# A change to a kernel

A Trainium2 kernel in raw Bass. Each change is traced through the code before it is run; then its result is given, and at the end why.

## The inputs

From the reference program:

~~~python
kernel_name = 'mk_perceiver_d1_seqx_r8_a9fd08'
~~~

The reference program's inputs, by name, type and shape:

~~~text
x: float32 [16, 64, 128]
ctx_1024: float32 [16, 1601, 128]
mask_BxSxS2_if1: int32 [16, 64, 1601]
L0_xattn_Wq: float32 [128, 128]
L0_xattn_bq: float32 [128]
L0_xattn_Wk: float32 [128, 128]
L0_xattn_bk: float32 [128]
L0_xattn_Wv: float32 [128, 128]
L0_xattn_bv: float32 [128]
L0_xattn_Wo: float32 [128, 128]
L0_xattn_bo: float32 [128]
L0_attn_Wq: float32 [1024, 128]
L0_attn_Wk: float32 [1024, 128]
L0_attn_Wv: float32 [1024, 128]
L0_attn_Wo: float32 [128, 1024]
L0_attn_rel_bias: float32 [32, 16]
L0_ffn_router_w: float32 [128, 8]
L0_ffn_router_b: float32 [8]
L0_ffn_w1: float32 [8, 128, 512]
L0_ffn_b1: float32 [8, 512]
L0_ffn_w2: float32 [8, 512, 128]
L0_ffn_b2: float32 [8, 128]
~~~

## The kernel

This version passes the check below. Parts that the changes do not touch are left out, as marked.

~~~python
from contextlib import ExitStack
import concourse.bass as bass
from concourse import mybir
F32 = mybir.dt.float32
F32R = mybir.dt.float32r
BF16 = mybir.dt.bfloat16
I32 = mybir.dt.int32
U32 = mybir.dt.uint32
ALU = mybir.AluOpType
ACT = mybir.ActivationFunctionType
AX = mybir.AxisListType
P = 128
B, SQ, D, SK = 16, 64, 128, 1601
NH, DK = 16, 8
NG = 4
KS = 96
NT = -(-SK // P)
TAIL = SK - (NT - 1) * P
SKP = SK + SK % 2
CH = 4
CW = [512, 512, 512, TAIL]
NJ = 8
UNITS = CH * NJ
TOK = B * SQ
NTT = TOK // P
EPS = 1e-5
MASKED = -10000.0
MARK = -125.0 * 2.0 ** 60
MARK_TO_MASKED = 80.0 * 2.0 ** -60
CHUNK_STEPS = {0: (1, 3, 0), 1: (1, 3, 1), 2: (1, 3, 2), 3: (2, 0, 0), 4: (2, 0, 1), 5: (2, 0, 2),
               6: (2, 1, 0), 7: (2, 1, 1), 8: (2, 1, 2), 10: (2, 2, 0), 11: (2, 2, 1), 12: (2, 2, 2)}
UNIT_SLOTS = [2, 3, 3, 3, 3, 2, 4, 4, 4, 4, 0, 0, 0]
UNIT_AT = [sum(UNIT_SLOTS[:t]) for t in range(NT)]
MAX_SLOT = 10
RELOC = 2 * 6 * 16
def tile_rows(t):
    return P if t < NT - 1 else TAIL
def cross_attention(nc, io, keep):
    ou, xall, cst, ones = keep.ou, keep.x, keep.constants, keep.ones
    ctxb, ctail, mraw = keep.context, keep.tail, keep.mask_raw
    with ExitStack() as ctx:
        def sb(name, shape, dt=F32):
            return ctx.enter_context(nc.sbuf_tensor(name, shape, dt))
        def sem(name):
            return ctx.enter_context(nc.semaphore(name))
        kst = [sb(f"key_stack{i}", [KS + 2, NG, SKP], F32R) for i in range(2)]
        vx = sb("values", [P, 2, NT, 2 * P])
        st_hi = sb("keys_hi", [P, SK], F32R)
        st_lo = sb("keys_lo", [P, SK], F32R)
        ctxT = sb("context_T", [P, 2, 512])
        probs = sb("probs", [P, 2, 1024])
        q1 = [sb(f"q_pass1_{i}", [KS, 1024], F32R) for i in range(2)]
        q2 = [sb(f"q_pass2_{i}", [KS + 2, 1024], F32R) for i in range(2)]
        qr = sb("q_roles", [P, NG, TOK])
        a1 = [sb(f"mark_pass1_{i}", [P, SK], BF16) for i in range(2)]
        a2 = [sb(f"mark_pass2_{i}", [SQ, SK], BF16) for i in range(2)]
        sjunk = sb("masked_scores_junk", [P, 2, 512], BF16)
        mx = sb("chunk_max", [P, 2, NJ, CH])
        mxr = sb("row_max", [P, NJ])
        asum = sb("mark_sum", [P, 2])
        flr = sb("max_floor", [P, 2])
        negm = sb("neg_max", [P, NJ])
        mh = sb("neg_max_hi_lo", [P, 2 * NJ])
        mrow = sb("neg_max_rows", [2 * NJ, 2, P])
        flag = sb("any_masked", [1, 2], I32)
        xn = sb("x_normed", [P, NTT, D])
        ajunk = xn[:, :, :].rearrange("p t d -> p (t d)").bitcast(BF16)[:, 0:SK]
        xnT = sb("x_normed_T", [P, TOK])
        bst = sb("ln_stats", [P, NTT, 6])
# ... lines 70 to 82 left out
        s2 = [ctx.enter_context(nc.psum_tensor(f"scores{i}", [P, 1024], F32)) for i in range(2)]
        s1 = [ctx.enter_context(nc.psum_tensor(f"scores_rows{i}", [P, 512], F32)) for i in range(2)]
        po = ctx.enter_context(nc.psum_tensor("out_acc", [P, 512], F32))
        pc = ctx.enter_context(nc.psum_tensor("chunk", [P, 512], F32))
        const_landed = sem("const_landed")
        x_landed = sem("x_landed")
        w_landed = sem("w_landed")
        kvw_landed = sem("kvw_landed")
        ctx_landed = [sem(f"ctx_landed{i}") for i in range(2)]
        mask_landed = sem("mask_landed")
        mark_ready = sem("mark_ready")
        mark2_ready = sem("mark2_ready")
        q1_ready = sem("q1_ready")
        q2_ready = sem("q2_ready")
        reloc_landed = [sem(f"reloc_landed{i}") for i in range(2)]
        negmax_landed = sem("negmax_landed")
        tp_ready = sem("tp_ready")
        ctxT_copied = sem("ctxT_copied")
        kproj_ready = sem("kproj_ready")
        khi_ready = sem("khi_ready")
        klo_ready = sem("klo_ready")
        vproj_ready = sem("vproj_ready")
        v_copied = sem("v_copied")
        unit_ready = sem("unit_ready")
        unit_done = sem("unit_done")
        marksum_ready = sem("marksum_ready")
        max_chain = sem("max_chain")
        negmax_ready = sem("negmax_ready")
        negmax_rows = sem("negmax_rows")
        negmax_copied = sem("negmax_copied")
        scores_ready = sem("scores_ready")
        exp_done = sem("exp_done")
        pv_done = sem("pv_done")
# ... lines 116 to 132 left out
        def one(ap, b):
            return ap[b] if isinstance(b, int) else ap[bass.ds(b, 1)].squeeze(0)
        @block.sync
        def _(sp):
            sp.dma_start(xall[:, :, :], io["x"].rearrange("b s d -> (b s) d").rearrange("(t p) d -> p t d", p=P)).then_inc(x_landed, 16)
            sp.dma_start(cst[:, :], io["constants"]).then_inc(const_landed, 16)
            def load_ctx(b, par):
                src = one(io["ctx"], b)
                if not (isinstance(b, int) and b < 2):
                    sp.wait_ge(tp_ready, CH * (b - 1))
                sp.dma_start(ctxb[:, par, :, :, :].rearrange("p c j d -> p c (j d)"),
                             src[0:3 * 512, :].rearrange("(c p j) d -> p c (j d)", p=P, j=4)).then_inc(ctx_landed[par], 16)
                sp.dma_start(ctail[:, par, :], src[3 * 512:SK, :]).then_inc(ctx_landed[par], 16)
            def load_mask(b):
                if not (isinstance(b, int) and b < 1):
                    sp.wait_ge(mark_ready, b)
                for r in range(2):
                    sp.dma_start(mraw[SQ * r:SQ * r + SQ, :], one(io["mask"], b)).then_inc(mask_landed, 16)
            def relocate(b, par, half, roles=(0, 1, 2)):
                sp.wait_ge(klo_ready, CH * b + 2 * (half + 1))
                lo, hi = (0, 1024) if half == 0 else (1024, SK)
                if half == 0 and not (isinstance(b, int) and b < 2):
                    sp.wait_ge(scores_ready, NT * (b - 2) + 8)
                for role in roles:
                    src = (st_hi, st_lo, st_hi)[role]
                    for g in range(NG):
                        sp.dma_start(kst[par][32 * role:32 * role + 32, g, lo:hi].bitcast(F32),
                                     src[32 * g:32 * g + 32, lo:hi].bitcast(F32)).then_inc(reloc_landed[half], 16)
            def send_negmax(b, par):
                sp.wait_ge(negmax_copied, b + 1)
                sp.wait_ge(q2_ready, b + 1)
                for r in range(2):
                    sp.dma_start(q2[par][KS + r:KS + r + 1, :].rearrange("p (k c) -> p k c", c=P).bitcast(F32),
                                 mrow[NJ * r:NJ * r + NJ, par, :]).then_inc(negmax_landed, 16)
            load_ctx(0, 0)
            sp.dma_start(wk[:, :], io["Wk"]).then_inc(kvw_landed, 16)
            sp.dma_start(wv[:, :], io["Wv"]).then_inc(kvw_landed, 16)
            sp.dma_start(bk[:, :], io["bk"].rearrange("(p a) -> p a", a=1)).then_inc(kvw_landed, 16)
            sp.dma_start(wq[:, :], io["Wq"]).then_inc(w_landed, 16)
            with nc.allow_non_contiguous_dma(reason="a bias of 128 values"):
                for r in range(3):
                    sp.dma_start(bqr[32 * r:32 * r + 32, :], io["bq"].rearrange("(g c) -> c g", c=32)).then_inc(w_landed, 16)
            load_mask(0)
            load_ctx(1, 1)
            relocate(0, 0, 0)
            relocate(0, 0, 1)
            load_mask(1)
            relocate(1, 1, 0, (0, 1))
            send_negmax(0, 0)
            relocate(1, 1, 0, (2,))
            def batch(b, par, chunks, pass1):
                if chunks:
                    load_ctx(b + 2, par)
                    load_mask(b + 2)
                if pass1:
                    relocate(b + 1, 1 - par, 1)
                if chunks:
                    relocate(b + 2, par, 0, (0, 1))
                if pass1:
                    send_negmax(b + 1, 1 - par)
                if chunks:
                    relocate(b + 2, par, 0, (2,))
            with sp.Fori(0, B // 2 - 1) as i:
                batch(2 * i, 0, True, True)
                batch(2 * i + 1, 1, True, True)
            batch(B - 2, 0, False, True)
            sp.wait_ge(tp_ready, CH * B)
            keep.weights.load(sp, io)
            sp.wait_ge(mark_ready, B)
            keep.weights.load_rest(sp, io)
        @block.gpsimd
        def _(pool):
            for k in range(2):
                pool.memset(kst[k][KS:KS + 2, :, :].bitcast(F32), 1.0).then_inc(ones_ready, 1)
            pool.wait_ge(ones_ready, 2)
            pool.memset(vx[:, 1, :, :], 0.0).then_inc(ones_ready, 1)
            pool.wait_ge(ones_ready, 3)
            for k in range(2):
                pool.memset(kst[k][0:KS, :, SK:SKP].bitcast(F32), 0.0).then_inc(ones_ready, 1)
            pool.memset(vx[:, 1, :, :].rearrange("p t (h e) -> p (t h) e", e=16)[:, :, DK:DK + 1], 1.0).then_inc(init_done, 1)
            pool.wait_ge(ones_ready, 5)
            def spread(dst, b, ready):
                out = dst[0:KS, :].rearrange("p (g h q) -> p g h q", g=NG, h=4)
                for h in range(4):
                    op = pool.tensor_tensor(out[:, :, h, :], qr[0:KS, :, b * SQ:(b + 1) * SQ] if isinstance(b, int)
                                            else qr[0:KS, :, bass.ds(b * SQ, SQ)],
                                            bd[:, h:h + 1].unsqueeze(1).to_broadcast([KS, NG, SQ]), ALU.mult)
                op.then_inc(ready, 1)
            def marks(b, par):
                if not (isinstance(b, int) and b < 2):
                    pool.wait_ge(unit_done, UNITS * (b - 1))
                pool.wait_ge(mask_landed, 32 * (b + 1))
                pool.sem_inc(pool_passed, 1)
                pool.tensor_scalar(a1[par][:, :], mraw[:, :], 0, MARK, ALU.is_le, ALU.mult).then_inc(mark_ready, 1)
            def marks2(b, par):
                pool.wait_ge(mark_ready, b + 1)
                pool.sem_inc(pool_passed, 1)
                pool.tensor_copy(a2[par][:, :], a1[par][0:SQ, :]).then_inc(mark2_ready, 1)
            marks(0, 0)
            pool.wait_ge(const_landed, 16)
            pool.wait_ge(qr_ready, NG)
            spread(q1[0], 0, q1_ready)
            spread(q2[0], 0, q2_ready)
            marks2(0, 0)
            spread(q1[1], 1, q1_ready)
            marks(1, 1)
            spread(q2[1], 1, q2_ready)
            marks2(1, 1)
            def batch(b, par):
                pool.wait_ge(unit_ready, UNITS * (b + 1))
                pool.sem_inc(pool_passed, 1)
                spread(q1[par], b + 2, q1_ready)
                marks(b + 2, par)
                pool.wait_ge(scores_ready, NT * (b + 1))
                pool.sem_inc(pool_passed, 1)
                spread(q2[par], b + 2, q2_ready)
                marks2(b + 2, par)
            with pool.Fori(0, B // 2 - 1) as i:
                batch(2 * i, 0)
                batch(2 * i + 1, 1)
        @block.scalar
        def _(act):
# ... lines 255 to 259 left out
            def chunk_copy(b, par, c, step, pc=pc):
                q = CH * b + c
                w = CW[c]
                if step == 0:
                    act.wait_ge(tp_ready, q + 1)
                    if c < 3:
                        nc.scalar.activation(ctxT[:, c % 2, :].rearrange("d (p j) -> d j p", j=4),
                                             pc[:, :].rearrange("d (j p) -> d j p", j=4), ACT.Copy).then_inc(ctxT_copied, 1)
                    else:
                        nc.scalar.activation(ctxT[:, c % 2, 0:w], pc[:, 0:w], ACT.Copy).then_inc(ctxT_copied, 1)
                elif step == 1:
                    act.wait_ge(kproj_ready, q + 1)
                    if not (isinstance(b, int) and b < 1):
                        act.wait_ge(reloc_landed[c // 2], RELOC * b)
                    nc.scalar.activation(st_hi[:, 512 * c:512 * c + w], pc[:, 0:w], ACT.Identity, bias=bk[:, 0:1]).then_inc(khi_ready, 1)
                else:
                    act.wait_ge(vproj_ready, q + 1)
                    if not (isinstance(b, int) and b < 2):
                        act.wait_ge(pv_done, NT * (b - 2) + min(4 * c + 3, NT - 1) + 3)
                    n = 4 if c < 3 else 1
                    r = P if c < 3 else TAIL
                    nc.scalar.activation(vx[0:r, par, 4 * c:4 * c + n, :].rearrange("p t (h e) -> p t h e", e=16)[:, :, :, 0:DK],
                                         pc[0:r, 0:n * P].rearrange("p (t h d) -> p t h d", t=n, d=DK), ACT.Copy).then_inc(v_copied, 1)
            def exp(b, par, t):
                s = NT * b + t
                k = (NT * par + t) % 2
                r = tile_rows(t)
                act.wait_ge(scores_ready, s + 1)
                act.wait_ge(pv_done, s + 1)
                nc.scalar.activation(probs[0:r, k, :], s2[k][0:r, :], ACT.Exp).then_inc(exp_done, 1)
            def mark_sum(b, par):
                act.wait_ge(mark_ready, b + 1)
                nc.scalar.activation(ajunk[:, :], a1[par][:, :], ACT.Identity, accum_out=asum[:, par:par + 1]).then_inc(marksum_ready, 1)
            def query_hi(g):
                act.wait_ge(qp_ready, g + 1)
                nc.scalar.activation(qr[0:KS, g, :].bitcast(F32R), s2[(g + 1) % 2][0:KS, :], ACT.Identity,
                                     bias=bqr[:, g:g + 1]).then_inc(qhi_ready, 1)
# ... lines 297 to 299 left out
            for c in (0, 2):
                for k in (c, c + 1):
                    chunk_copy(0, 0, k, 0, (pc, po)[k % 2])
                if c == 2:
                    query_hi(0)
                    query_hi(1)
                for step in (1, 2):
                    for k in (c, c + 1):
                        chunk_copy(0, 0, k, step, (pc, po)[k % 2])
            query_hi(2)
            query_hi(3)
            act.wait_ge(xnT_ready, 1)
            mark_sum(0, 0)
            for c in range(3):
                for step in range(3):
                    chunk_copy(1, 1, c, step)
            def batch(b, par, chunks, pass1):
                for t in range(NT):
                    ahead, c, step = CHUNK_STEPS.get(t - 1, (9, 0, 0))
                    if (ahead == 1 and pass1) or (ahead == 2 and chunks):
                        chunk_copy(b + ahead, (par + ahead) % 2, c, step)
                    exp(b, par, t)
                    if t == 3 and pass1:
                        mark_sum(b + 1, 1 - par)
                if chunks:
                    ahead, c, step = CHUNK_STEPS[NT - 1]
                    chunk_copy(b + ahead, par, c, step)
            with act.Fori(0, B // 2 - 1) as i:
                batch(2 * i, 0, True, True)
                batch(2 * i + 1, 1, True, True)
            batch(B - 2, 0, False, True)
            batch(B - 1, 1, False, False)
        @block.tensor
        def _(pe):
            def turn_tokens():
                for n in range(NTT):
                    pe.wait_ge(xn_ready, n + 1)
                    last = nc.tensor.transpose(s2[0][:, P * n:P * n + P], xn[:, n, :], ident)
                last.then_inc(xnT_ready, 1)
            def query(g):
                pe.wait_ge(xnT_copied, 1)
                if g >= 2:
                    pe.wait_ge(qr_ready, g - 1)
                for n in range(2):
                    last = nc.tensor.matmul(s2[(g + 1) % 2][0:KS, 512 * n:512 * n + 512], wqr[:, g, :, :].rearrange("p r c -> p (r c)"),
                                            xnT[:, 512 * n:512 * n + 512], start=True, stop=True)
                last.then_inc(qp_ready, 1)
            def chunk(b, par, c, step, pc=pc):
                q = CH * b + c
                w = CW[c]
                if step == 0:
                    if c == 0:
                        pe.wait_ge(ctx_landed[par], 16 * (b - par) + 32)
                    if not isinstance(b, int) or b > 0:
                        pe.wait_ge(v_copied, q)
                    elif c >= 2:
                        pe.wait_ge(v_copied, c - 1)
                    for j in range(4 if c < 3 else 1):
                        last = (nc.tensor.transpose(pc[:, P * j:P * j + P], ctxb[:, par, c, j, :], ident) if c < 3 else
                                nc.tensor.transpose(pc[:, 0:TAIL], ctail[:, par, :], ident[0:TAIL, 0:TAIL]))
                    last.then_inc(tp_ready, 1)
                elif step == 1:
                    pe.wait_ge(ctxT_copied, q + 1)
                    nc.tensor.matmul(pc[:, 0:w], wk[:, :], ctxT[:, c % 2, 0:w], start=True, stop=True).then_inc(kproj_ready, 1)
                else:
                    pe.wait_ge(klo_ready, q + 1)
                    for j in range(4 if c < 3 else 1):
                        r = P if c < 3 else TAIL
                        last = nc.tensor.matmul(pc[0:r, P * j:P * j + P], ctxT[:, c % 2, P * j:P * j + r], wv[:, :], start=True, stop=True)
                    last.then_inc(vproj_ready, 1)
            def unit(b, par, k):
                c, j = divmod(k, NJ)
                u = UNITS * b + k
                if k == 0:
                    pe.wait_ge(q1_ready, b + 1)
                if k in (0, 2 * NJ):
                    pe.wait_ge(reloc_landed[c // 2], RELOC * (b + 1))
                if not (isinstance(b, int) and u < 2):
                    pe.wait_ge(unit_done, u - 1)
                w = CW[c] + CW[c] % 2
                nc.tensor.matmul(s1[k % 2][:, 0:w], q1[par][0:KS, P * j:P * j + P],
                                 kst[par][0:KS, j // 2, 512 * c:512 * c + w], start=True, stop=True).then_inc(unit_ready, 1)
            def max_rows(b, par):
                pe.wait_ge(negmax_ready, b + 1)
                nc.tensor.transpose(s1[0][0:2 * NJ, 0:P], mh[:, :], ident)
                nc.tensor.matmul(s1[0][0:1, P:P + 1], asum[:, par:par + 1], ones[:, :], start=True, stop=True).then_inc(negmax_rows, 1)
            def score_rows(par, t, p0, p1, first):
                k = (NT * par + t) % 2
                r = tile_rows(t)
                for g in range(NG):
                    last = nc.tensor.matmul(s2[k][0:r, 256 * g:256 * g + 256], kst[par][p0:p1, g, P * t:P * t + r],
                                            q2[par][p0:p1, 256 * g:256 * g + 256], start=first and g % 2 == 0, stop=True,
                                            skip_group_check=True)
                return last
            def mark_scores(par, t):
                k = (NT * par + t) % 2
                r = tile_rows(t)
                for f in range(3):
                    for n in range(2):
                        nc.tensor.matmul(s2[k][0:r, 512 * n:512 * n + 512], a2[par][:, P * t:P * t + r],
                                         mrhs[:, f, :, :].rearrange("p h q -> p (h q)"), start=False, stop=True, skip_group_check=True)
            def scores(b, par, t, masked):
                if t == 0:
                    pe.wait_ge(negmax_landed, 32 * (b + 1))
                pe.wait_ge(exp_done, NT * b + t + 1)
                with pe.If(masked > 0):
                    score_rows(par, t, 0, KS, True)
                    mark_scores(par, t)
                    score_rows(par, t, KS, KS + 2, False).then_inc(scores_ready, 1)
                with pe.Else():
                    score_rows(par, t, 0, KS + 2, True).then_inc(scores_ready, 1)
            def pv(b, par, t, half):
                s = NT * b + t
                k = (NT * par + t) % 2
                r = tile_rows(t)
                if half == 0:
                    pe.wait_ge(exp_done, s + 3)
                    if t == 0:
                        pe.wait_ge(out_bank_free, b + 1)
                for c in range(4):
                    j = 4 * half + c
                    last = nc.tensor.matmul(po[32 * c:32 * c + 32, P * half:P * half + P], vx[0:r, par, t, 32 * j:32 * j + 32],
                                            probs[0:r, k, P * j:P * j + P], start=(t == 0 and half == 0), stop=(t == NT - 1), skip_group_check=True)
                if half == 1:
                    last.then_inc(pv_done, 1)
            pe.wait_ge(const_landed, 16)
# ... lines 426 to 430 left out
            for c in (0, 2):
                for k in (c, c + 1):
                    chunk(0, 0, k, 0, (pc, po)[k % 2])
                if c == 2:
                    query(0)
                    query(1)
                for step in (1, 2):
                    for k in (c, c + 1):
                        chunk(0, 0, k, step, (pc, po)[k % 2])
                if c == 0:
                    turn_tokens()
            query(2)
            query(3)
            for n in range(9):
                chunk(1, 1, n // 3, n % 3)
                for k in range(4 * n, min(4 * n + 4, UNITS)):
                    unit(0, 0, k)
            max_rows(0, 0)
            def batch(b, par, chunks, pass1):
                pe.wait_ge(negmax_copied, b + 1)
                pe.wait_ge(mark2_ready, b + 1)
                pe.sem_inc(pe_passed, 1)
                masked = pe.value_load(flag[0:1, par:par + 1], min_val=0, max_val=1)
                for t in range(NT):
                    scores(b, par, t, masked)
                    fill = list(range(UNIT_AT[t], UNIT_AT[t] + UNIT_SLOTS[t])) if pass1 else []
                    for half in range(2):
                        if fill:
                            unit(b + 1, 1 - par, fill.pop(0))
                        if t > 0:
                            pv(b, par, t - 1, half)
                    if len(fill) > 1:
                        unit(b + 1, 1 - par, fill.pop(0))
                    ahead, c, step = CHUNK_STEPS.get(t, (9, 0, 0))
                    if (ahead == 1 and pass1) or (ahead == 2 and chunks):
                        chunk(b + ahead, (par + ahead) % 2, c, step)
                    for k in fill:
                        unit(b + 1, 1 - par, k)
                    if t == MAX_SLOT and pass1:
                        max_rows(b + 1, 1 - par)
                pv(b, par, NT - 1, 0)
                pv(b, par, NT - 1, 1)
            with pe.Fori(0, B // 2 - 1) as i:
                batch(2 * i, 0, True, True)
                batch(2 * i + 1, 1, True, True)
            batch(B - 2, 0, False, True)
            batch(B - 1, 1, False, False)
        @block.vector
        def _(dve):
            seq = [0]
            def link(op):
                seq[0] += 1
                op.then_inc(dve_seq, 1)
                dve.wait_ge(dve_seq, seq[0])
# ... lines 485 to 507 left out
            dve.wait_ge(const_landed, 16)
            for f, w in enumerate((1.0, -1.0, MARK_TO_MASKED)):
                nc.vector.tensor_scalar(mrhs[:, f, :, :], ident[0:SQ, 0:SQ].unsqueeze(1).to_broadcast([SQ, 8, SQ]), w, None, ALU.mult)
            def query_lo(g):
                dve.wait_ge(qhi_ready, g + 1)
                nc.vector.scalar_tensor_tensor(out=qr[64:96, g, :], in0=s2[(g + 1) % 2][64:96, :], scalar=bqr[64:96, g:g + 1],
                                               in1=qr[64:96, g, :], op0=ALU.add, op1=ALU.subtract).then_inc(qr_ready, 1)
            def key_lo(b, c, pc=pc):
                q = CH * b + c
                w = CW[c]
                dve.wait_ge(khi_ready, q + 1)
                nc.vector.scalar_tensor_tensor(out=st_lo[:, 512 * c:512 * c + w], in0=pc[:, 0:w], scalar=bk[:, 0:1],
                                               in1=st_hi[:, 512 * c:512 * c + w].bitcast(F32), op0=ALU.add,
                                               op1=ALU.subtract).then_inc(klo_ready, 1)
            def unit(b, par, k):
                c, j = divmod(k, NJ)
                if k == 0:
                    dve.wait_ge(mark_ready, b + 1)
                dve.wait_ge(unit_ready, UNITS * b + k + 1)
                dve.sem_inc(dve_passed, 1)
                nc.vector.tensor_tensor_reduce(out=sjunk[:, k % 2, 0:CW[c]], in0=s1[k % 2][:, 0:CW[c]], in1=a1[par][:, 512 * c:512 * c + CW[c]],
                                               scale=1.0, scalar=-3.0e38, op0=ALU.add, op1=ALU.max,
                                               accum_out=mx[:, par, j, c:c + 1]).then_inc(unit_done, 1)
            def find_max(b, par):
                n = 5 * b
                def then(op, k):
                    op.then_inc(max_chain, 1)
                    dve.wait_ge(max_chain, n + k)
                dve.wait_ge(marksum_ready, b + 1)
                nc.vector.tensor_scalar(flr[:, 0:1], asum[:, par:par + 1], 0.0, -3.0e38, ALU.is_equal, ALU.mult).then_inc(max_chain, 1)
                dve.wait_ge(unit_done, UNITS * (b + 1))
                nc.vector.tensor_reduce(mxr[:, :], mx[:, par, :, :], axis=AX.X, op=ALU.max).then_inc(max_chain, 1)
                dve.wait_ge(max_chain, n + 2)
                then(nc.vector.tensor_scalar(flr[:, 1:2], flr[:, 0:1], MASKED, None, ALU.add), 3)
                then(nc.vector.tensor_scalar(negm[:, :], mxr[:, :], flr[:, 1:2], -1.0, ALU.max, ALU.mult), 4)
                then(nc.vector.tensor_copy(mh[:, 0:NJ].bitcast(F32R), negm[:, :]), 5)
                nc.vector.tensor_tensor(mh[:, NJ:2 * NJ].bitcast(F32R), negm[:, :], mh[:, 0:NJ], ALU.subtract).then_inc(negmax_ready, 1)
            def copy_max(b, par):
                dve.wait_ge(negmax_rows, b + 1)
                nc.vector.tensor_copy(mrow[:, par, :], s1[0][0:2 * NJ, 0:P])
                nc.vector.tensor_scalar(flag[0:1, par:par + 1], s1[0][0:1, P:P + 1], 0.0, None, ALU.is_lt).then_inc(negmax_copied, 1)
            key_lo(0, 0, pc)
            key_lo(0, 1, po)
            dve.wait_ge(xnT_ready, 1)
            nc.vector.tensor_copy(xnT[:, :], s2[0][:, :]).then_inc(xnT_copied, 1)
            query_lo(0)
            query_lo(1)
            key_lo(0, 2, pc)
            key_lo(0, 3, po)
            query_lo(2)
            query_lo(3)
            for n in range(9):
                if n % 3 == 2:
                    key_lo(1, n // 3)
                for k in range(4 * n, min(4 * n + 4, UNITS)):
                    unit(0, 0, k)
            find_max(0, 0)
            copy_max(0, 0)
            def batch(pair, par, chunks, pass1):
                b = 2 * pair + par
                for t in range(NT):
                    fill = list(range(UNIT_AT[t], UNIT_AT[t] + UNIT_SLOTS[t])) if pass1 else []
                    if fill:
                        unit(b + 1, 1 - par, fill.pop(0))
                    ahead, c, step = CHUNK_STEPS.get(t - 1, (9, 0, 0))
                    if step == 1 and ((ahead == 1 and pass1) or (ahead == 2 and chunks)):
                        key_lo(b + ahead, c)
                    for k in fill:
                        unit(b + 1, 1 - par, k)
                    if t == MAX_SLOT - 1 and pass1:
                        find_max(b + 1, 1 - par)
                    if t == MAX_SLOT + 1 and pass1:
                        copy_max(b + 1, 1 - par)
                dve.wait_ge(pv_done, NT * (b + 1) + 2)
                nc.vector.tensor_copy(ou[:, pair, :, par, :] if isinstance(b, int) else ou[:, bass.ds(pair, 1), :, par, :].squeeze(1),
                                      po[:, 0:2 * P].rearrange("p (k q) -> p k q", q=SQ)).then_inc(out_bank_free, 1)
            with dve.Fori(0, B // 2 - 1) as i:
                batch(i, 0, True, True)
                batch(i, 1, True, True)
            batch(B // 2 - 1, 0, False, True)
            batch(B // 2 - 1, 1, False, False)
KVH, DH = 4, 64
GA = 4
NE, NHID = 8, 512
HC = NHID // P
NBKT = 32
FAR = -1.0e30
def self_attention(nc, io, keep):
# ... lines 596 to 598 left out
    with ExitStack() as ctx:
        def sb(name, shape, dt=F32):
            return ctx.enter_context(nc.sbuf_tensor(name, shape, dt))
        def sem(name):
            return ctx.enter_context(nc.semaphore(name))
# ... lines 604 to 630 left out
        wide = [ctx.enter_context(nc.psum_tensor(f"bank_pair{i}", [P, 1024], F32)) for i in range(2)]
        ps = [None] * 4 + [ctx.enter_context(nc.psum_tensor(f"bank{i}", [P, 512], F32)) for i in range(4, 8)]
        def half_bank(k):
            return wide[k // 2][:, 512 * (k % 2):512 * (k % 2) + 512]
        dve_seq = sem("attn_dve_seq")
        pool_seq = sem("attn_pool_seq")
# ... lines 637 to 674 left out
        def _(sp):
            sp.wait_ge(rel_copied, 1)
            for h in range(KVH):
                row = rel[h:h + 1, :]
                sp.dma_start(bias_rev[:, h, :], bass.AP(row.tensor, row.offset, [row.ap[0], [1, SQ], [1, SQ]])).then_inc(rev_landed, 16)
# ... lines 680 to 696 left out
        def _(act):
            for m in range(NTT // 2):
# ... lines 699 to 704 left out
                if m == 2:
                    act.wait_ge(wT_ready, 1)
                    for k in range(4):
                        op = nc.scalar.activation(wT[:, k, :], (wide[0][:, 0:256], wide[0][:, 256:512], wide[0][:, 512:768], wide[0][:, 768:1024])[k],
                                                  ACT.Copy, scale=0.25 if k in (1, 2) else 1.0)
                    op.then_inc(wT_copied, 1)
            for th in range(2):
# ... lines 712 to 726 left out
        def _(pe):
            pe.wait_ge(rbm_ready, 1)
            nc.tensor.matmul(ps[7][0:KVH, 0:2 * SQ - 1], rbm[:, :], weights.onehot, start=True, stop=True).then_inc(rel_ready, 1)
            def turn(m):
                if m >= 2:
                    pe.wait_ge(o_normed, m - 1)
                for n in range(2):
                    for k in range(4):
                        last = nc.tensor.transpose(wide[m % 2][:, 512 * n + P * k:512 * n + P * k + P],
                                                   ou[:, 2 * m + n, k, :, :].rearrange("p b q -> p (b q)"), ident)
                last.then_inc(o_turned, 1)
            def turn_back(m):
                pe.wait_ge(o_normed, m + 1)
                if m >= 2:
                    pe.wait_ge(oT_copied, m - 1)
                for n in range(2):
                    last = nc.tensor.transpose(ps[4 + m % 2][:, P * n:P * n + P], on[:, 2 * m + n, :], ident)
                last.then_inc(oT_ready, 1)
            def project(m):
                pe.wait_ge(oT_copied, m + 1)
                if m == 0:
                    pe.wait_ge(weights.landed, 16 * weights.count)
                if m == 1:
                    pe.wait_ge(rel_copied, 1)
                if m >= 2:
                    pe.wait_ge(x1_ready, m - 1)
                for n in range(2):
                    last = nc.tensor.matmul(ps[6 + m % 2][:, P * n:P * n + P], oT[:, m % 2, n, :], weights.out1, start=True, stop=True)
                last.then_inc(y1_ready, 1)
            def turn_tokens(hf):
                for n in range(4):
                    pe.wait_ge(xn_ready, 4 * hf + n + 1)
                    last = nc.tensor.transpose(half_bank(2 + hf)[:, P * n:P * n + P], xn[:, 4 * hf + n, :], ident)
                last.then_inc(xnT_ready, 1)
# ... lines 761 to 783 left out
            def project_tokens(th):
                pe.wait_ge(xnT_copied, th + 1)
                for k in range(4):
                    if th == 0 and k == 1:
                        pe.wait_ge(far_set, 2)
                    if th == 0 and k == 2:
                        pe.wait_ge(x1_ready, NTT // 2)
                    if th == 1:
# ... lines 792 to 804 left out
            def scores(n):
                pe.wait_ge(proj_copied, 4 + 2 * (n % 2) + 2 if n < 2 else 8)
                if n == 0:
                    pe.wait_ge(proj_copied, 8)
                if n >= 2:
                    pe.wait_ge(s_biased, n - 1)
                for h in range(KVH):
                    r = DH * (h % 2)
                    last = nc.tensor.matmul(ps[4 + 2 * (n % 2) + h % 2][:, P * (h // 2):P * (h // 2) + P], qT[r:r + DH, h // 2, P * n:P * n + P],
                                            kT[r:r + DH, h // 2, P * n:P * n + P], start=True, stop=True)
                last.then_inc(s_ready, 1)
            def turn_probs(n):
                pe.wait_ge(p_ready, n + 1)
                if n >= 2:
                    pe.wait_ge(pT_copied, n - 1)
                elif n == 0:
                    pe.wait_ge(v_copied, NTT // 2)
                for h in range(KVH):
                    last = nc.tensor.transpose(half_bank(n % 2)[:, P * h:P * h + P], pn[:, n % 2, h, :], ident)
                last.then_inc(pT_ready, 1)
            def attend(n):
                pe.wait_ge(pT_copied, n + 1)
                if n >= 2:
                    pe.wait_ge(keep.x2_ready, n - 1)
                for h in range(KVH):
                    r = DH * (h % 2)
                    last = nc.tensor.matmul(half_bank(2 + n % 2)[r:r + DH, P * (h // 2):P * (h // 2) + P], va[:, n, DH * h:DH * h + DH],
                                            prT[:, n % 2, P * h:P * h + P], start=True, stop=True, skip_group_check=True)
                last.then_inc(ao_ready, 1)
            def project_out(n):
                pe.wait_ge(ao_copied, n + 1)
                for h in range(2):
                    last = nc.tensor.matmul(half_bank(2 + n % 2)[:, 256:256 + P], aoT[:, n % 2, P * h:P * h + P], wT[:, 3, P * h:P * h + P],
                                            start=(h == 0), stop=(h == 1), skip_group_check=True)
                last.then_inc(y2_ready, 1)
# ... lines 840 to 851 left out
            def link(op):
                seq[0] += 1
                op.then_inc(dve_seq, 1)
                dve.wait_ge(dve_seq, seq[0])
# ... lines 856 to 876 left out
            def residual(m):
                dve.wait_ge(y1_ready, m + 1)
                if m == 0:
                    dve.wait_ge(bo_added, 1)
                nc.vector.tensor_tensor(x[:, 2 * m:2 * m + 2, :], x[:, 2 * m:2 * m + 2, :],
                                        ps[6 + m % 2][:, 0:2 * P].rearrange("p (n d) -> p n d", n=2), ALU.add).then_inc(x1_ready, 1)
            def statistics(hf):
                dve.wait_ge(x1_ready, 2 * hf + 2)
                for n in range(4 * hf, 4 * hf + 4):
                    last = nc.vector.bn_stats(bst[:, n, :], x[:, n, :])
                link(last)
                for n in range(4 * hf, 4 * hf + 4):
                    last = nc.vector.bn_aggr(bag[:, n, :], bst[:, n, :])
                last.then_inc(var_ready, 1)
            def norm(hf):
                dve.wait_ge(std_ready, hf + 1)
                h = 4 * hf
                link(nc.vector.reciprocal(rstd[:, h:h + 4], rstd[:, h:h + 4]))
                for n in range(h, h + 4):
                    nc.vector.tensor_scalar(xn[:, n, :], x[:, n, :], bag[:, n, 0:1], rstd[:, n:n + 1], ALU.subtract, ALU.mult).then_inc(xn_ready, 1)
# ... lines 897 to 917 left out
            def copy_values(m):
                dve.wait_ge(v_ready, m + 1)
                nc.vector.tensor_copy(va[:, 2 * m:2 * m + 2, :].rearrange("p n c -> p (n c)"), half_bank(m % 2)).then_inc(v_copied, 1)
# ... lines 921 to 945 left out
def experts(nc, io, keep):
# ... lines 947 to 949 left out
    with ExitStack() as ctx:
        def sb(name, shape, dt=F32):
            return ctx.enter_context(nc.sbuf_tensor(name, shape, dt))
        def sem(name):
            return ctx.enter_context(nc.semaphore(name))
# ... lines 955 to 977 left out
        ps = [ctx.enter_context(nc.psum_tensor(f"moe_bank{i}", [P, 512], F32)) for i in range(8)]
# ... lines 979 to 1005 left out
        def _(sp):
            def load(e, par):
                w1_d, w2_d = (io[k][e] if isinstance(e, int) else io[k][bass.ds(e, 1)].squeeze(0) for k in ("w1", "w2"))
                if not isinstance(e, int):
                    sp.wait_ge(h_ready, 8 * (e - 1))
                sp.dma_start(w1[:, par, :], w1_d).then_inc(w1_landed[par], 16)
                if not isinstance(e, int):
                    sp.wait_ge(y_ready, 2 * (e - 1))
                sp.dma_start(w2[:, par, :, :], w2_d.rearrange("(c p) n -> p c n", p=P)).then_inc(w2_landed[par], 16)
# ... lines 1015 to 1029 left out
        def _(pool):
            pool.iota(iota[:, :], pattern=[[1, NE]], base=0, channel_multiplier=0,
                      allow_small_or_imprecise_dtypes=True).then_inc(iota_ready, 1)
        @block.scalar
        def _(act):
# ... lines 1035 to 1041 left out
            def relu(e, par):
                for k in range(8):
                    c, th = divmod(k, 2)
                    col = b1[:, HC * e + c:HC * e + c + 1] if isinstance(e, int) else b1[:, bass.ds(HC * e + c, 1)]
                    if k == 0 and not (isinstance(e, int) and e < 2):
                        act.wait_ge(y_ready, 2 * (e - 1))
                    act.wait_ge(h_ready, 8 * e + k + 1)
                    act.sem_inc(act_passed, 1)
                    nc.scalar.activation(hT[:, par, c, 512 * th:512 * th + 512], ps[k % 4][:, :], ACT.Relu, bias=col).then_inc(h_copied, 1)
# ... lines 1051 to 1056 left out
        def _(pe):
# ... lines 1058 to 1067 left out
            def hidden(e, par):
                pe.wait_ge(w1_landed[par], 8 * (e - par) + 16)
                for k in range(8):
                    c, th = divmod(k, 2)
                    if not (isinstance(e, int) and 8 * e + k < 4):
                        pe.wait_ge(h_copied, 8 * e + k - 3)
                    nc.tensor.matmul(ps[k % 4][:, :], w1[:, par, P * c:P * c + P], xnT[:, 512 * th:512 * th + 512], start=True, stop=True).then_inc(h_ready, 1)
            def combine(e, par):
                pe.wait_ge(w2_landed[par], 8 * (e - par) + 16)
                pe.wait_ge(h_copied, 8 * e + 8)
                for g in range(2):
                    if not (isinstance(e, int) and e == 0):
                        pe.wait_ge(y_added, 2 * e + g)
                    for n in range(4 * g, 4 * g + 4):
                        for c in range(HC):
                            last = nc.tensor.matmul(ps[6 + g][:, P * (n % 4):P * (n % 4) + P], hT[:, par, c, P * n:P * n + P],
                                                    w2[:, par, c, :], start=(c == 0), stop=(c == HC - 1))
                    last.then_inc(y_ready, 1)
# ... lines 1086 to 1104 left out
        def _(dve):
            seq = [0]
            def link(op):
                seq[0] += 1
                op.then_inc(dve_seq, 1)
                dve.wait_ge(dve_seq, seq[0])
# ... lines 1111 to 1157 left out
            def add(e):
                for g in range(2):
                    dve.wait_ge(y_ready, 2 * e + g + 1)
                    if not (isinstance(e, int) and e == 0):
                        dve.wait_ge(y_added, 2 * e + g)
                    for n in range(4 * g, 4 * g + 4):
                        col = gate[:, n, e:e + 1] if isinstance(e, int) else gate[:, n, bass.ds(e, 1)]
                        op = nc.vector.scalar_tensor_tensor(out=x[:, n, :], in0=ps[6 + g][:, P * (n % 4):P * (n % 4) + P], scalar=col,
                                                            in1=x[:, n, :], op0=ALU.mult, op1=ALU.add)
                    op.then_inc(y_added, 1)
# ... lines 1168 to 1172 left out
class AttentionWeights:
# ... lines 1174 to 1186 left out
    def load(self, sp, io):
        for k, name in enumerate(("aWq", "aWk", "aWv")):
            sp.dma_start(self.qkv[:, k, :, :].rearrange("r g (h m) -> r (g h) m", h=2),
                         io[name].rearrange("(b r) m -> r b m", r=P)).then_inc(self.landed, 16)
        sp.dma_start(self.onehot, io["bucket_onehot"]).then_inc(self.landed, 16)
    def load_rest(self, sp, io):
        sp.dma_start(self.o.rearrange("p g c -> p (g c)"), io["aWo"]).then_inc(self.landed, 16)
        sp.dma_start(self.out1, io["Wo"]).then_inc(self.landed, 16)
        sp.dma_start(self.bv, io["bv"].unsqueeze(0).to_broadcast([P, P])).then_inc(self.landed, 16)
        sp.dma_start(self.bo, io["bo"].unsqueeze(0).to_broadcast([P, P])).then_inc(self.landed, 16)
        sp.dma_start(self.flip, io["flip"]).then_inc(self.landed, 16)
        sp.dma_start(self.rel_bias, io["rel_bias"]).then_inc(self.landed, 16)
def perceiver_program(nc, io):
    keep = Kept()
    with ExitStack() as ctx:
        def sb(name, shape, dt=F32):
            return ctx.enter_context(nc.sbuf_tensor(name, shape, dt))
# ... lines 1204 to 1208 left out
        keep.tail = sb("context_tail", [TAIL, 2, D])
        keep.mask_raw = sb("mask_raw", [P, SK], I32)
        keep.x2_ready = ctx.enter_context(nc.semaphore("x2_ready"))
        keep.weights = AttentionWeights(keep.context, keep.tail, keep.mask_raw, ctx.enter_context(nc.semaphore("attn_w_landed")))
# ... lines 1213 to 1224 left out
    half, exact = NBKT // 2, NBKT // 4
# ... lines 1226 to 1232 left out
_INS = {"x": "x", "ctx_1024": "ctx", "mask_BxSxS2_if1": "mask", "L0_xattn_Wq": "Wq", "L0_xattn_bq": "bq",
# ... lines 1234 to 1237 left out
def kernel(**inputs):
# ... lines 1239 to 1243 left out
    for name, short in _INS.items():
        arrays[f"in_{name}"] = a = _np.ascontiguousarray(inputs[name])
        io[short] = nc.dram_tensor(f"in_{name}", a.shape, mybir.dt.from_np(a.dtype), kind="ExternalInput").ap()
    for name, a in shape_constants().items():
        arrays[f"shape_{name}"] = a
        io[name] = nc.dram_tensor(f"shape_{name}", a.shape, mybir.dt.from_np(a.dtype), kind="ExternalInput").ap()
    io["out"] = nc.dram_tensor("out", (B, SQ, D), F32, kind="ExternalOutput").ap()
# ... lines 1251 to 1254 left out
~~~

## The check

Each version is built for the chip and then run in the instruction-level simulator with its race detector on. The run must end, and the outputs must be finite and agree with the reference within bounds. A version can fail by a data race, a semaphore race, a deadlock, NaN or inf, wrong values, a read of memory that it has not written, or a refusal by the build. The simulator fills memory that was never written with NaN and refuses most reads of bytes that still belong to an earlier tile. The race detector takes semaphore waits and drains, with what follows from them, as order. Queue order serves between TensorE's matmuls and transposes, except in the row-tile case below; on another engine it does not order a compute instruction's write after an earlier compute instruction's read, whatever the distance. It also counts as data races, when nothing orders them, two engines on one PSUM bank and 32-partition quadrant, reads included; two matmuls from different row tiles of one tiling mode into one bank and quadrant; and two Pool instructions in which different Q7 cores both read or both write the same 16 partitions, the cores being counted from each operand's start partition. A wait on an engine's compute instruction covers its earlier compute instructions. Most reads of SBUF or PSUM bytes last written under another tensor's name are refused, padding included.

## Change 1, to the kernel above

~~~diff
--- before.py
+++ after.py
@@ -29,10 +29,18 @@
 MARK_TO_MASKED = 80.0 * 2.0 ** -60
 CHUNK_STEPS = {0: (1, 3, 0), 1: (1, 3, 1), 2: (1, 3, 2), 3: (2, 0, 0), 4: (2, 0, 1), 5: (2, 0, 2),
                6: (2, 1, 0), 7: (2, 1, 1), 8: (2, 1, 2), 10: (2, 2, 0), 11: (2, 2, 1), 12: (2, 2, 2)}
-UNIT_SLOTS = [2, 3, 3, 3, 3, 2, 4, 4, 4, 4, 0, 0, 0]
-UNIT_AT = [sum(UNIT_SLOTS[:t]) for t in range(NT)]
-MAX_SLOT = 10
-RELOC = 2 * 6 * 16
+UNIT_SLOTS = [1, 2, 1, 2, 1, 1, 3, 5, 8]
+AHEAD_SLOTS = [2, 2, 2, 2]
+MAX_SLOT = 9
+PART = [0, 1, 2, 2]
+RELOC = 12 * 16
+def slot_units(t, pass1, chunks):
+    n = len(UNIT_SLOTS)
+    if t < n:
+        first = NJ + sum(UNIT_SLOTS[:t])
+        return [(1, first + k) for k in range(UNIT_SLOTS[t])] if pass1 else []
+    first = sum(AHEAD_SLOTS[:t - n])
+    return [(2, first + k) for k in range(AHEAD_SLOTS[t - n])] if chunks else []
 def tile_rows(t):
     return P if t < NT - 1 else TAIL
 def cross_attention(nc, io, keep):
@@ -94,7 +102,7 @@
         mark2_ready = sem("mark2_ready")
         q1_ready = sem("q1_ready")
         q2_ready = sem("q2_ready")
-        reloc_landed = [sem(f"reloc_landed{i}") for i in range(2)]
+        reloc_landed = [sem(f"reloc_landed{i}") for i in range(3)]
         negmax_landed = sem("negmax_landed")
         tp_ready = sem("tp_ready")
         ctxT_copied = sem("ctxT_copied")
@@ -148,16 +156,16 @@
                     sp.wait_ge(mark_ready, b)
                 for r in range(2):
                     sp.dma_start(mraw[SQ * r:SQ * r + SQ, :], one(io["mask"], b)).then_inc(mask_landed, 16)
-            def relocate(b, par, half, roles=(0, 1, 2)):
-                sp.wait_ge(klo_ready, CH * b + 2 * (half + 1))
-                lo, hi = (0, 1024) if half == 0 else (1024, SK)
-                if half == 0 and not (isinstance(b, int) and b < 2):
-                    sp.wait_ge(scores_ready, NT * (b - 2) + 8)
-                for role in roles:
-                    src = (st_hi, st_lo, st_hi)[role]
+            def relocate(b, par, part):
+                chunks = [c for c in range(CH) if PART[c] == part]
+                sp.wait_ge(klo_ready, CH * b + chunks[-1] + 1)
+                if part < 2 and not (isinstance(b, int) and b < 2):
+                    sp.wait_ge(scores_ready, NT * (b - 2) + 4 * part + 4)
+                cols = slice(512 * chunks[0], 512 * chunks[-1] + CW[chunks[-1]])
+                for role, src in enumerate((st_hi, st_lo, st_hi)):
                     for g in range(NG):
-                        sp.dma_start(kst[par][32 * role:32 * role + 32, g, lo:hi].bitcast(F32),
-                                     src[32 * g:32 * g + 32, lo:hi].bitcast(F32)).then_inc(reloc_landed[half], 16)
+                        sp.dma_start(kst[par][32 * role:32 * role + 32, g, cols].bitcast(F32),
+                                     src[32 * g:32 * g + 32, cols].bitcast(F32)).then_inc(reloc_landed[part], 16)
             def send_negmax(b, par):
                 sp.wait_ge(negmax_copied, b + 1)
                 sp.wait_ge(q2_ready, b + 1)
@@ -177,21 +185,21 @@
             relocate(0, 0, 0)
             relocate(0, 0, 1)
             load_mask(1)
-            relocate(1, 1, 0, (0, 1))
+            relocate(0, 0, 2)
+            relocate(1, 1, 0)
+            relocate(1, 1, 1)
             send_negmax(0, 0)
-            relocate(1, 1, 0, (2,))
             def batch(b, par, chunks, pass1):
                 if chunks:
                     load_ctx(b + 2, par)
                     load_mask(b + 2)
                 if pass1:
-                    relocate(b + 1, 1 - par, 1)
+                    relocate(b + 1, 1 - par, 2)
                 if chunks:
-                    relocate(b + 2, par, 0, (0, 1))
+                    relocate(b + 2, par, 0)
+                    relocate(b + 2, par, 1)
                 if pass1:
                     send_negmax(b + 1, 1 - par)
-                if chunks:
-                    relocate(b + 2, par, 0, (2,))
             with sp.Fori(0, B // 2 - 1) as i:
                 batch(2 * i, 0, True, True)
                 batch(2 * i + 1, 1, True, True)
@@ -229,13 +237,13 @@
                 pool.sem_inc(pool_passed, 1)
                 pool.tensor_copy(a2[par][:, :], a1[par][0:SQ, :]).then_inc(mark2_ready, 1)
             marks(0, 0)
+            marks2(0, 0)
+            marks(1, 1)
             pool.wait_ge(const_landed, 16)
             pool.wait_ge(qr_ready, NG)
             spread(q1[0], 0, q1_ready)
             spread(q2[0], 0, q2_ready)
-            marks2(0, 0)
             spread(q1[1], 1, q1_ready)
-            marks(1, 1)
             spread(q2[1], 1, q2_ready)
             marks2(1, 1)
             def batch(b, par):
@@ -270,7 +278,7 @@
                 elif step == 1:
                     act.wait_ge(kproj_ready, q + 1)
                     if not (isinstance(b, int) and b < 1):
-                        act.wait_ge(reloc_landed[c // 2], RELOC * b)
+                        act.wait_ge(reloc_landed[PART[c]], RELOC * b)
                     nc.scalar.activation(st_hi[:, 512 * c:512 * c + w], pc[:, 0:w], ACT.Identity, bias=bk[:, 0:1]).then_inc(khi_ready, 1)
                 else:
                     act.wait_ge(vproj_ready, q + 1)
@@ -372,15 +380,19 @@
                 u = UNITS * b + k
                 if k == 0:
                     pe.wait_ge(q1_ready, b + 1)
-                if k in (0, 2 * NJ):
-                    pe.wait_ge(reloc_landed[c // 2], RELOC * (b + 1))
+                if j == 0:
+                    pe.wait_ge(reloc_landed[PART[c]], RELOC * (b + 1))
+                if k == (0 if isinstance(b, int) else AHEAD_SLOTS[0]) and not (isinstance(b, int) and b == 0):
+                    pe.wait_ge(negmax_copied, b)
                 if not (isinstance(b, int) and u < 2):
                     pe.wait_ge(unit_done, u - 1)
                 w = CW[c] + CW[c] % 2
                 nc.tensor.matmul(s1[k % 2][:, 0:w], q1[par][0:KS, P * j:P * j + P],
                                  kst[par][0:KS, j // 2, 512 * c:512 * c + w], start=True, stop=True).then_inc(unit_ready, 1)
-            def max_rows(b, par):
+            def max_rows(b, par, ahead):
                 pe.wait_ge(negmax_ready, b + 1)
+                if ahead:
+                    pe.wait_ge(unit_done, UNITS * (b + 1) + AHEAD_SLOTS[0] - 1)
                 nc.tensor.transpose(s1[0][0:2 * NJ, 0:P], mh[:, :], ident)
                 nc.tensor.matmul(s1[0][0:1, P:P + 1], asum[:, par:par + 1], ones[:, :], start=True, stop=True).then_inc(negmax_rows, 1)
             def score_rows(par, t, p0, p1, first):
@@ -445,7 +457,9 @@
                 chunk(1, 1, n // 3, n % 3)
                 for k in range(4 * n, min(4 * n + 4, UNITS)):
                     unit(0, 0, k)
-            max_rows(0, 0)
+            max_rows(0, 0, False)
+            for k in range(NJ):
+                unit(1, 1, k)
             def batch(b, par, chunks, pass1):
                 pe.wait_ge(negmax_copied, b + 1)
                 pe.wait_ge(mark2_ready, b + 1)
@@ -453,21 +467,20 @@
                 masked = pe.value_load(flag[0:1, par:par + 1], min_val=0, max_val=1)
                 for t in range(NT):
                     scores(b, par, t, masked)
-                    fill = list(range(UNIT_AT[t], UNIT_AT[t] + UNIT_SLOTS[t])) if pass1 else []
+                    fill = slot_units(t, pass1, chunks)
                     for half in range(2):
                         if fill:
-                            unit(b + 1, 1 - par, fill.pop(0))
+                            ahead, k = fill.pop(0)
+                            unit(b + ahead, (par + ahead) % 2, k)
                         if t > 0:
                             pv(b, par, t - 1, half)
-                    if len(fill) > 1:
-                        unit(b + 1, 1 - par, fill.pop(0))
+                    for ahead, k in fill:
+                        unit(b + ahead, (par + ahead) % 2, k)
                     ahead, c, step = CHUNK_STEPS.get(t, (9, 0, 0))
                     if (ahead == 1 and pass1) or (ahead == 2 and chunks):
                         chunk(b + ahead, (par + ahead) % 2, c, step)
-                    for k in fill:
-                        unit(b + 1, 1 - par, k)
                     if t == MAX_SLOT and pass1:
-                        max_rows(b + 1, 1 - par)
+                        max_rows(b + 1, 1 - par, chunks)
                 pv(b, par, NT - 1, 0)
                 pv(b, par, NT - 1, 1)
             with pe.Fori(0, B // 2 - 1) as i:
@@ -563,21 +576,23 @@
                     unit(0, 0, k)
             find_max(0, 0)
             copy_max(0, 0)
+            for k in range(NJ):
+                unit(1, 1, k)
+            def lower_keys(b, t, chunks, pass1):
+                ahead, c, step = CHUNK_STEPS.get(t - 1, (9, 0, 0))
+                if step == 1 and ((ahead == 1 and pass1) or (ahead == 2 and chunks)):
+                    key_lo(b + ahead, c)
             def batch(pair, par, chunks, pass1):
                 b = 2 * pair + par
                 for t in range(NT):
-                    fill = list(range(UNIT_AT[t], UNIT_AT[t] + UNIT_SLOTS[t])) if pass1 else []
-                    if fill:
-                        unit(b + 1, 1 - par, fill.pop(0))
-                    ahead, c, step = CHUNK_STEPS.get(t - 1, (9, 0, 0))
-                    if step == 1 and ((ahead == 1 and pass1) or (ahead == 2 and chunks)):
-                        key_lo(b + ahead, c)
-                    for k in fill:
-                        unit(b + 1, 1 - par, k)
+                    if t == MAX_SLOT + 1 and pass1:
+                        copy_max(b + 1, 1 - par)
+                    for n, (ahead, k) in enumerate(slot_units(t, pass1, chunks)):
+                        if n == 1:
+                            lower_keys(b, t, chunks, pass1)
+                        unit(b + ahead, (par + ahead) % 2, k)
                     if t == MAX_SLOT - 1 and pass1:
                         find_max(b + 1, 1 - par)
-                    if t == MAX_SLOT + 1 and pass1:
-                        copy_max(b + 1, 1 - par)
                 dve.wait_ge(pv_done, NT * (b + 1) + 2)
                 nc.vector.tensor_copy(ou[:, pair, :, par, :] if isinstance(b, int) else ou[:, bass.ds(pair, 1), :, par, :].squeeze(1),
                                       po[:, 0:2 * P].rearrange("p (k q) -> p k q", q=SQ)).then_inc(out_bank_free, 1)
~~~

### Trace

1. The diff, hunk by hunk.
- Constants: `UNIT_SLOTS` gets 9 entries, `AHEAD_SLOTS` has 4, `PART = [0, 1, 2, 2]`, `RELOC = 192`, and `slot_units` is new.
- `reloc_landed`: 2 semaphores become 3.
- `relocate`: copies per part (chunk 0, chunk 1, chunks 2 and 3), still writing `kst` from `st_hi`/`st_lo`.
- Sync prologue and batch: new order of relocations around `send_negmax`.
- Pool prologue: `marks2(0, 0)` and `marks(1, 1)` move ahead of the spreads.
- ACT `chunk_copy` step 1: waits on `reloc_landed[PART[c]]`.
- PE `unit`: reloc wait at each `j == 0`, plus a `negmax_copied` wait. `max_rows` gains a `unit_done` wait.
- PE prologue: units 0 to 7 of batch 1. PE batch: uses `slot_units`, and chunks follow all units.
- DVE prologue: the same 8 units. DVE batch: `copy_max` moves to the slot start, and `key_lo` goes through `lower_keys` inside the unit loop.

2. Unit counts. `UNIT_SLOTS` sums to 1+2+1+2+1+1+3+5+8 = 24, starting at unit NJ = 8, so units 8 to 31 of batch b+1 fall in slots 0 to 8. `AHEAD_SLOTS` sums to 8, so units 0 to 7 of batch b+2 fall in slots 9 to 12. With prologue units 0 to 7 of batch 1, each batch gets 32. PE and DVE both iterate `slot_units` in the same order. `find_max` comes at t = 8 after unit 31, and `max_rows` at t = 9. The counts agree.

3. Relocation counts. A part issues 3 roles x 4 groups = 12 DMAs, each +16, so 192 = `RELOC`. Can a later part's increments satisfy an earlier wait? PE waits for 192 on `reloc_landed[0]` at unit(0,0,0), before it issues chunk(1,1,0,1). `relocate(1, 1, 0)` waits for `klo_ready` >= 5, which needs that projection. So the wait has passed before new increments begin. Part 1 is similar: unit 8 is issued in n = 2, before chunk(1,1,1,1), on which klo 6 depends. Part 2 is incremented only by `relocate(0, 0, 2)` until batch 0. Closed for the prologue.

4. Pool reorder: does `marks(1, 1)` ahead of the spreads block something it needs? It waits for `mask_landed` 64. The second `load_mask` follows `relocate(0, 0, 1)`, which waits for klo 2. The DVE's `key_lo(0, 0, pc)` and `key_lo(0, 1, po)` are issued before any `query_lo`, and the printed lines on their way wait for nothing from the spreads. `load_mask(1)` itself waits for `mark_ready` 1, given by `marks(0, 0)`. Then `relocate(0, 0, 2)` waits for klo 4, also reached in the DVE prologue. No cycle appears here.

5. Prologue units of batch 1. unit(1,1,0) has an integer b = 1, so k == 0 triggers `pe.wait_ge(negmax_copied, b)`, that is 1, and the write to `s1[0]` follows the DVE's `copy_max(0, 0)`. It needs `reloc_landed[0]` >= 384, from `relocate(1, 1, 0)` after klo 5, which `key_lo(1, 0)` gives. `q1_ready` 2 comes from Pool, and the DVE's `mark_ready` 2 from `marks(1, 1)`. u = 32 needs `unit_done` 31. The units complete. `send_negmax(0, 0)` follows `relocate(1, 1, 1)`, which needs klo 6, from `key_lo(1, 1)`. That is met as well, so batch 0 can start.

6. `klo_ready` at entry to batch 0. `key_lo(0, 0..3)` gives 4 and the n loop gives `key_lo(1, 0..2)`, total 7. The eighth increment, `key_lo(1, 3)`, belongs to batch 0.

7. Who calls `key_lo` in batch 0? `lower_keys` uses `CHUNK_STEPS.get(t - 1)` and acts only for step 1. The step-1 entries are at 1, 4, 7 and 11, so the wanted slots are t = 2, 5, 8 and 12. The call is under `if n == 1:` inside `for n, (ahead, k) in enumerate(slot_units(...))`. Does the loop reach n = 1 in each of those slots?
- t = 2: `UNIT_SLOTS[2]` = 1, so n takes only 0. No call.
- t = 5: `UNIT_SLOTS[5]` = 1. No call.
- t = 8: 8 units, called, chunk (2, 1).
- t = 12: `AHEAD_SLOTS[3]` = 2, called, chunk (2, 2).

There is no call after the loop for short slots. The removed code called `key_lo` independently of the unit count. So `key_lo(b + 1, 3)` and `key_lo(b + 2, 0)` are never emitted.

8. Consequence, traced in batch 0.
- PE t = 0: unit 8, then chunk(1,1,3,0).
- PE t = 1: units 9 and 10, then chunk(1,1,3,1), giving `kproj_ready` 8.
- ACT t = 2: `chunk_copy(1, 1, 3, 1)`. Its wait `reloc_landed[2]` >= 192 is met, and it raises `khi_ready` to 8.
- PE t = 2: unit 11, then chunk(1,1,3,2), which does `pe.wait_ge(klo_ready, q + 1)` with q = 4 + 3 = 7, so it needs 8. The count is 7.
- DVE t = 2: only unit 11. At t = 3 it wants unit 12 and waits for `unit_ready` 32 + 13 = 45, while PE has issued units up to 11, so the count is 44.

PE waits for a DVE increment that is not issued in time, and the DVE waits for a PE matmul behind that wait. Could a later `key_lo` release it? The next one is at t = 8, behind the DVE's blocked unit 12. Nothing else increments `klo_ready`.

9. The others stall with them. Sync sits in `relocate(1, 1, 2)` at klo 8. ACT at t = 3 waits for `vproj_ready` of chunk(1,1,3,2). Pool waits for `unit_ready` 64. Every engine is held, in the first trip of the Fori and with no data dependence.

10. Other places, briefly. `max_rows` with `ahead` waits for `unit_done` UNITS*(b+1)+1, so unit 0 of the next batch has been read out of `s1[0]` before the transpose overwrites it. The symbolic unit 2 waits for `negmax_copied` b, and the DVE's `copy_max` at t = 10 precedes its own unit 2, so that order is consistent. `relocate` into part 0 of `kst` waits for 4 score tiles, which cover columns 0 to 511, and part 1 waits for 8. No earlier race shows before the stall.

11. Weighing. The missing `key_lo(1, 3)` is certain on every schedule and is met in slot 2 of the first batch, before any output is written. The accesses before it are ordered by the waits in steps 3 to 5. The left-out lines would have to increment `klo_ready` to change this, and the printed `key_lo` is where that is done. The forecast is a deadlock: PE on `klo_ready` >= 8, DVE on `unit_ready` >= 45.

Verdict before the run: it deadlocks (chance of passing: 2 in 100).

### Result

The version deadlocked.

~~~text
DeadlockException: Deadlock detected!
simulate(): machine quiescent with 9 timeline(s) still parked — deadlock:
  Core 0: PE waits for DVE, DVE waits for PE.
  The program has branches, so an instruction said to be still to come may never run.
  Core 0: PE is stuck at I-1229 (Matmult, kernel.py:376): klo_ready (Sem121) is 7 and must be >= 8. DVE I-3647 (TensorScalarPtr, kernel.py:532) would add 1, but comes 52 instructions after I-3578, where DVE is stuck; 3 more instructions would add to it.
  Core 0: DVE is stuck at I-3578 (EventSemaphore, just before kernel.py:541): unit_ready (Sem124) is 44 and must be >= 45. PE I-1134 (Matmult, kernel.py:390) adds 1 on each pass of its loop, and PE is stuck in that loop at I-1229; 87 more instructions would add to it.
  Core 0: SP is stuck at I-173 (DMACopy, kernel.py:167): klo_ready (Sem121) is 7 and must be >= 8. DVE I-3647 (TensorScalarPtr, kernel.py:532) would add 1, but comes 52 instructions after I-3578, where DVE is stuck; 3 more instructions would add to it.
  Core 0: ACT is stuck at I-5514 (FusedRegOps, just before kernel.py:289): vproj_ready (Sem122) is 7 and must be >= 8. PE I-1229 (Matmult, kernel.py:376) would add 1, but PE is stuck at it; 8 more instructions would add to it.
  Core 0: PL is stuck at I-416 (EventSemaphore, just before kernel.py:225): scores_ready (Sem131) is 3 and must be >= 13. PE I-1119 (Matmult, kernel.py:402) adds 1 on each pass of its loop, and PE is stuck in that loop at I-1229; 103 more instructions would add to it.
~~~

## Trying a fix

Step 7 found it: slots 2 and 5 hold one unit, so `if n == 1:` never calls `lower_keys`. Hence PE's `klo_ready` stays 7 of 8, and DVE's `unit_ready` 44 of 45. The repair calls it after the first unit, keeping the other slots' order.

~~~diff
--- before.py
+++ after.py
@@ -589,7 +589,7 @@
                         copy_max(b + 1, 1 - par)
                     for n, (ahead, k) in enumerate(slot_units(t, pass1, chunks)):
-                        if n == 1:
+                        unit(b + ahead, (par + ahead) % 2, k)
+                        if n == 0:
                             lower_keys(b, t, chunks, pass1)
-                        unit(b + ahead, (par + ahead) % 2, k)
                     if t == MAX_SLOT - 1 and pass1:
                         find_max(b + 1, 1 - par)
~~~

Slots 2, 5, 8 and 12 hold at least one unit whenever a key chunk is due, so each batch gets its four `key_lo` calls, once each. In slots 8 and 12 the order is unchanged; in 2 and 5 the call precedes the projection's wait. The risk is a race hidden in later batches, around `s1[0]` or `reloc_landed`; their printed waits appear to close both, so a pass is likely. Chance of passing: 88 in 100.

The patched version passed the check.

The pass confirms that the missing `key_lo` calls were the fault, and no second one showed; the patched version was not run on a chip. The patch cures it, adds no wait and gives up no part of the change. A due slot with no unit would still skip `lower_keys`; none exists here. The forecast's "the call precedes the projection's wait" is wrong: that wait is PE's. The call precedes DVE's next unit wait.

## Why change 1 failed

The rule is that a wait for at least a count holds its engine until increments supply that count, and an instruction behind a stuck wait on the same engine cannot supply it. It comes from the code's waits. Before the change `key_lo` stood outside any loop over units, so each due key was computed whatever the unit count. The Trainium skill's page on debugging hangs lists an unsatisfiable set of semaphore waits as a cause, so a chip would likely hang too (not run).

The trace in hindsight. The forecast was right, and by the true cause. Step 7 decided it, testing each due slot for n = 1; step 8's counts are those of the message.

Step 9 has one false statement: "Pool waits for `unit_ready` 64". In batch 0 the wait is `UNITS * (b + 1)` = 32, already met at 44. Pool stood at `scores_ready`, 3 against 13.

The first result settles the place of the stall and that the prologue reordering in steps 4 and 5 reaches batch 0. The patched version keeps the accesses of step 10, and they passed there. Steps 4, 8 and 11 took the left-out lines to add nothing to the waits; the run reached batch 0 and stopped with `klo_ready` at 7, which bears that out.

To carry over. When a per-slot action is moved inside a loop over another list and tied to one iteration index, check for every slot where the action is due that the list is long enough to reach that index, and count the increments that would go missing.
